# A change to a kernel

A Trainium2 kernel in raw Bass. Each change is traced through the code before it is run; then its result is given, and at the end why.

## The inputs

From the reference program:

~~~python
kernel_name = 'mk_xattn_ffn_d1_seqx_r8_d59c8d'
~~~

The reference program's inputs, by name, type and shape:

~~~text
x: float32 [64, 64, 256]
ctx_1024: float32 [64, 64, 128]
fside_BxSx2_0: float32 [64, 64, 2]
L0_xattn_Wq: float32 [256, 256]
L0_xattn_Wkv: float32 [128, 512]
L0_xattn_Wout: float32 [256, 256]
L0_xattn_bout: float32 [256]
L0_ffn_Wg: float32 [8, 256]
L0_ffn_W1: float32 [8, 176, 256]
L0_ffn_W2: float32 [8, 176, 256]
L0_ffn_W3: float32 [8, 256, 176]
~~~

## The kernel

This version passes the check below. Parts that the changes do not touch are left out, as marked.

~~~python
import math
from contextlib import ExitStack
import numpy as np
import concourse.bass as bass
from concourse import mybir
P = 128
ALU = mybir.AluOpType
ACT = mybir.ActivationFunctionType
F32 = mybir.dt.float32
BF16 = mybir.dt.bfloat16
I32 = mybir.dt.int32
U32 = mybir.dt.uint32
AX_X = mybir.AxisListType.X
MAGIC = 1.5 * 2.0 ** 23
EPS = 1e-5
class Turn:
    def __init__(self, i, c, u=2):
        self.i, self.c, self.u = i, c, u
    def plus(self, d):
        return Turn(self.i, self.c + d, self.u)
    def times(self, m, d=0):
        return self.i * (self.u * m) + (self.c * m + d)
    @property
    def n(self):
        return self.times(1)
    def slot(self, ring):
        return self.c % ring
    def round(self, ring):
        return self.i * (self.u // ring) + self.c // ring
    @property
    def par(self):
        return self.slot(2)
    @property
    def half(self):
        return self.round(2)
    def within(self, end):
        return not isinstance(self.i, int) or 0 <= self.n < end
def xattn_ffn_kernel(nc, x, ctx_in, pos, Wq, Wkv, Wout, bout, Wg, W1, W2, W3, out):
    B, N, D = x.shape
    CD = ctx_in.shape[2]
    E, H, _ = W1.shape
    TOKENS = B * N
    T = TOKENS // P
    KC = D // P
    HEADS, HD = 32, 8
    GH = 8
    G = HEADS // GH
    GW = GH * HD
    SCALE = float(np.float32(1.0) / np.sqrt(np.float32(HD)))
# ... lines 50 to 52 left out
    RC = TOKENS + P
    NBLK = 2 * TOKENS // P + E - 1
    SPARE = E - 1
    RW = D + 1
# ... lines 57 to 61 left out
    pos_rows = pos.rearrange("b n c -> (b n) c").rearrange("(t p) c -> p t c", p=P)
    routed = nc.dram_tensor("routed_rows", (E * RC + SPARE * P, RW), F32, kind="Internal").ap()
    results = nc.dram_tensor("result_rows", (2 * TOKENS, D), F32, kind="Internal").ap()
    with ExitStack() as es:
        def sb(name, shape, dt=F32):
            return es.enter_context(nc.sbuf_tensor(name, shape, dt))
        def sem(name):
            return es.enter_context(nc.semaphore(name))
# ... lines 70 to 87 left out
        kT = sb("kT", [P, 2, G, N])
        qbd = sb("qbd", [P, 2, G, P])
        km = sb("km", [P, 2, G, GH, N])
# ... lines 91 to 94 left out
        pT = sb("pT", [P, G, 512])
# ... lines 96 to 115 left out
        pos_sb = sb("pos_sb", [P, T, 2])
        ang = sb("ang", [P, 2, T, 2, 2])
        turns = sb("turns", [P, 2 * T * 4])
        cos_t = sb("cos_t", [P, T, 4])
        sin_t = sb("sin_t", [P, T, 2, 4])
# ... lines 121 to 125 left out
        pad_row = sb("pad_row", [P, RW])
        wq_raw = sb("wq_raw", [P, KC, D])
        wkv_raw = sb("wkv_raw", [P, 2 * D])
        wq_p = sb("wq_p", [P, KC, D])
        wk_p = sb("wk_p", [P, D])
        wv_p = sb("wv_p", [P, 2, P])
        wout_sb = sb("wout_sb", [P, KC, D])
        wg_raw = sb("wg_raw", [E, D])
        wgT = sb("wgT", [P, KC, E])
        w1a = sb("w1a", [P, E, D])
        w1b = sb("w1b", [H - P, E, D])
        w12T = sb("w12T", [P, E, KC, 2 * H])
        w3_raw = sb("w3_raw", [P, KC, E, H])
        w3T = sb("w3T", [HA, E, 2, D])
        cntf = sb("cntf", [1, E])
        nblk = sb("nblk", [1, E])
        nblk2 = sb("nblk2", [1, E])
        skip = sb("skip", [1, E])
        blk_end = sb("blk_end", [1, E])
        onesrow = sb("onesrow", [1, E])
        jrow_i = sb("jrow_i", [1, NBLK], I32)
        jrow = sb("jrow", [1, NBLK])
        ended = sb("ended", [1, NBLK, E])
        ended_n = sb("ended_n", [1, NBLK, E])
        blk_exp = sb("blk_exp", [1, NBLK])
        blk_first = sb("blk_first", [1, NBLK])
        blk_row = sb("blk_row", [1, NBLK])
        cnt_i = sb("cnt_i", [1, E], I32)
        exp_i = sb("exp_i", [1, NBLK], I32)
        row_i = sb("row_i", [1, NBLK], I32)
        RB = 4
        xb = sb("xb", [P, RB, RW])
        xbT = sb("xbT", [P, 2, D])
        act_h = sb("act_h", [P, 2, H])
        gated = sb("gated", [P, 2, H])
        blk_dest = sb("blk_dest", [P, RB], I32)
        wdiff = sb("wdiff", [P, T])
# ... lines 163 to 168 stand in the diff
        wf3_in = sem("wf3_in")
        in_tile = [sem("in_even"), sem("in_odd")]
        pool_const = sem("pool_const")
        pool_step = sem("pool_step")
        dve_const = sem("dve_const")
        dve_step = sem("dve_step")
        rope_tables = sem("rope_tables")
        wt_done = sem("wt_done")
        waits_over = sem("waits_over")
        wt_sb = [sem("wt_sb_even"), sem("wt_sb_odd")]
        stats1_done, mv1_done, rstd1_done, xn_done, xb_done = (
            sem(s) for s in ("stats1_done", "mv1_done", "rstd1_done", "xn_done", "xb_done"))
        eps1_done, eps2_done = sem("eps1_done"), sem("eps2_done")
        xT_done, xT_sb, qk_done, v_done, v_sb = (sem(s) for s in ("xT_done", "xT_sb", "qk_done", "v_done", "v_sb"))
        rope_done, rot_done = sem("rope_done"), sem("rot_done")
        kqT_done, kT_sb, qT_sb, km_done = (sem(s) for s in ("kqT_done", "kT_sb", "qT_sb", "km_done"))
        l_done, max_done, shift_done, exp_done, pt_done, pt_sb, pv_done = (
            sem(s) for s in ("l_done", "max_done", "shift_done", "exp_done", "pt_done", "pt_sb", "pv_done"))
        rden_done, norm_done, out_done, x1_done = (sem(s) for s in ("rden_done", "norm_done", "out_done", "x1_done"))
        stats2_done, mv2_done, rstd2_done, x2n_done = (
            sem(s) for s in ("stats2_done", "mv2_done", "rstd2_done", "x2n_done"))
        x2c_done = sem("x2c_done")
        x2T_done, x2T_sb, gate_done, top_done, rank_done, rank_read, slot_done = (
            sem(s) for s in ("x2T_done", "x2T_sb", "gate_done", "top_done", "rank_done", "rank_read", "slot_done"))
        route_step = sem("route_step")
# ... lines 194 to 201 stand in the diff
                             "y_done", "y_copied"))
        y_out = [sem(f"y_out{n}") for n in range(RB)]
        dest_done = sem("dest_done")
        wdiff_done, wexp_done, wtop_done = sem("wdiff_done"), sem("wexp_done"), sem("wtop_done")
        wg_done, wg_sb, w3_zero = sem("wg_done"), sem("wg_sb"), sem("w3_zero")
# ... lines 207 to 213 stand in the diff
        w2a = km[:, 0].rearrange("p g h k -> p (g h k)").rearrange("p (e d) -> p e d", e=E)
        w2b = km[0:H - P, 1].rearrange("p g h k -> p (g h k)").rearrange("p (e d) -> p e d", e=E)
        y_in = km[:].rearrange("p u g (b h) k -> p (u g) (b h k)", b=2).rearrange(
            "p (v k) (a d) -> p v k a d", k=2, d=D)
        o_sb = pT[:].rearrange("p v (a d) -> p v a d", a=2)
        y_half = rope_a[:].rearrange("p (a d) -> p a d", a=2)
        y_sb = shifted[:].rearrange("p a (b d) -> p (a b) d", b=2)
        hT = rope_b[0:HA].rearrange("p (a c t) -> p a c t", a=2, c=2)
        def weight_bank(n):
            if n < E * KC:
                return 1, n // KC, n % KC
            if n < E * KC + E:
                return 3, n - E * KC, 0
            n -= E * KC + E
            return 2, n // KC, n % KC
        def weight_copy(n):
            kind, e, c = weight_bank(n)
            ps = wt_banks[n % 4]
            if kind == 3:
# ... lines 233 to 238 stand in the diff
            k = (t.c - T) * 4 + slot
            return range(k * NWT // 12, (k + 1) * NWT // 12)
        block = es.enter_context(nc.Block())
        def apart(eng):
            eng.sem_inc(waits_over, 1)
        def wait_past(eng, semaphore, value):
            if not (isinstance(value, int) and value <= 0):
                eng.wait_ge(semaphore, value)
        def pipeline(eng, body):
            def do(stage, t, *args):
                if t.within(T):
                    stage(t, *args)
            for c in range(-4, 5):
                body(do, Turn(0, c))
            with eng.Fori(2, (T - 6) // 2) as i:
                body(do, Turn(i, 1))
                body(do, Turn(i, 2))
            for c in range(T - 5, T + 3):
                body(do, Turn(0, c))
        def blocks(eng, body, before, after, prepare=None):
            def do(stage, b):
                if b.within(NBLK):
                    stage(b)
            for c in range(-before, 7):
                body(do, Turn(0, c, 4))
            with eng.Fori(1, (NBLK - 7) // 4) as i:
                if prepare:
                    prepare(i)
                for c in range(3, 7):
# ... lines 268 to 273 stand in the diff
        def _(sp):
            def load_tile(t):
                wait_past(sp, xb_done, t.n - 1)
                apart(sp)
                wait_past(sp, xT_done, t.n - 1)
                apart(sp)
# ... lines 280 to 291 stand in the diff
                sp.dma_start(w3_raw[:, c], W3[:, c * P:(c + 1) * P, :].rearrange("e p h -> p e h")).then_inc(wf3_in, 16)
            sp.wait_ge(pool_const, N_POOL_CONST)
# ... lines 294 to 313 stand in the diff
            def load_block(b):
                wait_past(sp, bT_done, b.n - RB + 1)
                apart(sp)
                wait_past(sp, dest_done, b.n - RB + 1)
                apart(sp)
                row = sp.value_load(row_i[0:1, bass.ds(b.n, 1)], min_val=0, max_val=E * RC + (SPARE - 1) * P)
                sp.dma_start(xb[:, b.slot(RB), :], routed[bass.ds(row, P), :]).then_inc(blk_in[b.slot(RB)], 16)
            blocks(sp, lambda do, b: do(load_block, b), 0, 0)
            for n in range(RB):
                sp.wait_ge(y_out[n], 16 * ((NBLK - n + RB - 1) // RB))
            back = results.rearrange("(k r) d -> k r d", k=2)
            def load_results(i, u):
                for k in range(2):
                    r0 = i * (8 * P) + u * 2 * P
                    sp.dma_start(y_in[:, u, k], back[k, bass.ds(r0, 2 * P), :].rearrange("(a p) d -> p a d", p=P))\
                        .then_inc(y_back[u], 16)
            for u in range(4):
                load_results(0, u)
            with sp.Fori(1, T // 8) as i:
                for u in range(4):
                    sp.wait_ge(o_done, i * 8 + (2 * u - 6))
                    apart(sp)
                    load_results(i, u)
        @block.gpsimd
        def _(pool):
            nc.gpsimd.memset(minus_half[:], -0.5).then_inc(pool_const, 1)
# ... lines 340 to 342 left out
            nc.gpsimd.memset(pad_row[:], 0.0).then_inc(pool_step, 1)
# ... lines 344 to 353 left out
            nc.gpsimd.iota(dest_i[:], [[P, T], [TOKENS, 2]], base=0, channel_multiplier=1).then_inc(pool_const, 1)
            nc.gpsimd.iota(iota_ei[:], [[1, E]], base=0, channel_multiplier=0).then_inc(pool_const, 1)
            nc.gpsimd.iota(jrow_i[:], [[1, NBLK]], base=0, channel_multiplier=0).then_inc(pool_const, 1)
            nc.gpsimd.memset(pad_row[:, D:RW], float(NOWHERE)).then_inc(pool_const, 1)
            nc.gpsimd.memset(onesrow[:], 1.0).then_inc(pool_const, 1)
            def rstd_of_x(t):
# ... lines 360 to 362 left out
                nc.gpsimd.tensor_scalar(var_eps1[:], mv1[:, t.par, 1:2], EPS, None, ALU.add).then_inc(eps1_done, 1)
# ... lines 364 to 367 left out
            def rstd_of_x1(t):
# ... lines 369 to 371 left out
                nc.gpsimd.tensor_scalar(var_eps2[:], mv2[:, t.par, 1:2], EPS, None, ALU.add).then_inc(eps2_done, 1)
# ... lines 373 to 376 left out
            def normalise_x(t):
# ... lines 378 to 380 left out
                nc.gpsimd.tensor_scalar(xn[:, t.par, :], x_sb[:, t.par, :], mv1[:, t.par, 0:1],
                                        rstd1[:, t.par:t.par + 1], ALU.subtract, ALU.mult).then_inc(xn_done, 1)
            def add_bias(t):
                pool.wait_ge(w_in, 16 * N_W)
                nc.gpsimd.tensor_tensor(xres[:, bass.ds(t.n, 1), :].rearrange("p a d -> p (a d)"),
                                        x_sb[:, t.par, :], bout_sb[:], ALU.add).then_inc(xb_done, 1)
            def rotate(t):
                pool.wait_ge(rope_done, t.n + 1)
                wait_past(pool, kqT_done, t.n)
                nc.gpsimd.tensor_tensor(rot[:], rope_a[:], rope_b[:], ALU.add).then_inc(rot_done, 1)
            def mask_keys(t, first):
                pool.wait_ge(kT_sb, t.n + 1)
                wait_past(pool, l_done, t.times(G, -G))
                for g in range(first, first + 2):
                    nc.gpsimd.tensor_tensor(km[:, t.par, g], kT[:, t.par, g].unsqueeze(1).broadcast_to([P, GH, N]),
                                            mask[:].unsqueeze(2).broadcast_to([P, GH, N]), ALU.mult)\
                        .then_inc(km_done, 1)
            def scatter(t):
# ... lines 399 to 401 left out
                for k in range(2):
                    nc.gpsimd.indirect_dma_start(
                        routed[:, :], bass.IndirectOffsetOnAxis(ap=slots[:, t.par, k:k + 1], axis=0),
                        xs[:, t.par, k, :], None).then_inc(scattered[t.par], 16)
            pool.wait_ge(dve_const, N_DVE_CONST)
# ... lines 407 to 422 left out
            def store_block(b):
                pool.wait_ge(y_copied, b.n + 1)
                pool.wait_ge(dest_done, b.n + 1)
                apart(pool)
                nc.gpsimd.indirect_dma_start(
                    results[:, :], bass.IndirectOffsetOnAxis(ap=blk_dest[:, b.slot(RB):b.slot(RB) + 1], axis=0),
                    y_sb[:, b.slot(RB), :], None, bounds_check=2 * TOKENS - 1, oob_is_err=False)\
                    .then_inc(y_out[b.slot(RB)], 16)
            pool.wait_ge(wt_sb[0], NWT // 2)
            pool.wait_ge(wt_sb[1], NWT // 2)
            nc.gpsimd.memset(w3T[0:OVER, :, 1, :], 0.0).then_inc(w3_zero, 1)
            def ffn_body(do, b):
                do(take_dest, b)
                do(store_block, b.plus(-2))
            blocks(pool, ffn_body, 0, 2)
        @block.vector
        def _(dve):
            V = nc.vector
            def stats_of_x(t):
                dve.wait_ge(in_tile[t.par], t.half * 32 + 32)
                wait_past(dve, mv1_done, t.n)
                apart(dve)
                V.bn_stats(stats[:, 0, :], x_sb[:, t.par, :]).then_inc(stats1_done, 1)
            def mean_of_x(t):
                dve.wait_ge(stats1_done, t.n + 1)
                wait_past(dve, xn_done, t.n - 1)
                apart(dve)
# ... lines 450 to 455 stand in the diff
                                ps_qk[:].rearrange("p (s c) -> p s c", c=4),
                                cos.unsqueeze(1).broadcast_to([P, P, 4]), ALU.mult)
                for i in range(2):
                    sn = sin_t[:, bass.ds(t.n, 1), i, :].rearrange("p a c -> p (a c)")
                    o = rope_b[:].rearrange("p (s i h c) -> p s i h c", s=2 * G, i=2, c=4)[:, :, i]
                    q = ps_qk[:].rearrange("p (s i h c) -> p s i h c", s=2 * G, i=2, c=4)[:, :, 1 - i]
                    ins = V.tensor_tensor(o, q, sn.unsqueeze(1).unsqueeze(1).broadcast_to([P, 2 * G, GH, 4]), ALU.mult)
                ins.then_inc(rope_done, 1)
            def grouped_logits(g):
                return ps_l[g % 2][:].rearrange("p (h k) -> p h k", k=N)
            def peak(t, g):
                dve.wait_ge(l_done, t.times(G, g + 1))
                wait_past(dve, shift_done, t.times(G, g - 1))
                V.tensor_reduce(rowmax[:, g % 2, :], grouped_logits(g), AX_X, ALU.max).then_inc(max_done, 1)
            def shift(t, g):
                dve.wait_ge(max_done, t.times(G, g + 1))
                wait_past(dve, exp_done, t.times(G, g - 1))
                V.tensor_tensor(shifted[:, g % 2, :].rearrange("p (h k) -> p h k", k=N), grouped_logits(g),
                                rowmax[:, g % 2, :].unsqueeze(2).broadcast_to([P, GH, N]), ALU.subtract)\
                    .then_inc(shift_done, 1)
            def invert_sums(t):
                dve.wait_ge(pv_done, t.times(2, 2))
                wait_past(dve, norm_done, t.n)
                V.reciprocal(rden[:], ps_nd[:, D:2 * D]).then_inc(rden_done, 1)
            def normalise_attn(t):
                dve.wait_ge(rden_done, t.n + 1)
                wait_past(dve, out_done, t.n)
                V.tensor_tensor(attnT[:], ps_nd[:, 0:D], rden[:], ALU.mult).then_inc(norm_done, 1)
            def row(t):
                return xres[:, bass.ds(t.n, 1), :].rearrange("p a d -> p (a d)")
            def residual(t):
                dve.wait_ge(out_done, t.n + 1)
                dve.wait_ge(xb_done, t.n + 1)
                V.tensor_tensor(row(t), ps_vo[:, 0:D], row(t), ALU.add).then_inc(x1_done, 1)
# ... lines 490 to 499 left out
            def normalise_x1(t):
# ... lines 501 to 503 left out
                V.tensor_scalar(xs[:, t.par, 0, 0:D], row(t), mv2[:, t.par, 0:1], rstd2[:, t.par:t.par + 1],
                                ALU.subtract, ALU.mult).then_inc(x2n_done, 1)
                V.tensor_copy(xs[:, t.par, :, D:RW],
                              dest[:, bass.ds(t.n, 1), :].rearrange("p a k -> p (a k)").unsqueeze(2))\
# ... lines 508 to 513 left out
            def best_experts(t):
# ... lines 515 to 517 left out
                V.tensor_copy(topv[:, bass.ds(t.n, 1), :].rearrange("p a k -> p (a k)"), top8[:, 0:2])
# ... lines 519 to 522 left out
            def join_choices(t):
                dve.wait_ge(route_step, t.times(4, 3))
                wait_past(dve, rank_done, t.n)
                V.tensor_tensor(chosen[:], onehot[:, 0, :], onehot[:, 1, :], ALU.add).then_inc(top_done, 1)
            def place_tokens(t):
                dve.wait_ge(rank_done, t.n + 1)
                wait_past(dve, chosen_done, t.n)
                V.tensor_tensor(place[:], ps_vo[:, E:2 * E], region[:], ALU.add).then_inc(rank_read, 1)
                V.tensor_tensor(seen[:], seen[:], chosen[:], ALU.add).then_inc(chosen_done, 1)
            def select_places(t):
                dve.wait_ge(rank_read, t.n + 1)
                V.tensor_tensor(place2[:], onehot[:], place[:].unsqueeze(1).broadcast_to([P, 2, E]), ALU.mult)\
                    .then_inc(route_step, 1)
            def set_slots(t):
                dve.wait_ge(route_step, t.times(4, 4))
                with nc.allow_low_precision(reason="sums of one row number and zeros"):
                    V.tensor_reduce(slots[:, t.par, :], place2[:], AX_X, ALU.add).then_inc(slot_done, 1)
            steps = [0]
            def step(ins):
                steps[0] += 1
                ins.then_inc(dve_step, 1)
                dve.wait_ge(dve_step, steps[0])
            V.memset(qbd[:], 0.0).then_inc(dve_const, 1)
            V.memset(vst[:], 0.0).then_inc(dve_const, 1)
            V.memset(seen[:], 0.0).then_inc(dve_const, 1)
            V.memset(ones_bf[:], 1.0).then_inc(dve_const, 1)
            step(V.memset(ones_pair[:], 0.0))
            for par in range(2):
                for h in range(2):
                    ins = V.memset(ones_pair[64 * h:64 * h + 64, par, 16 * par + 8 * h:16 * par + 8 * h + 8], 1.0)
            ins.then_inc(dve_const, 1)
            dve.wait_ge(pool_const, N_POOL_CONST)
            V.tensor_reduce(mask[:], mask32[:].rearrange("p (a h) -> p h a", h=GH), AX_X, ALU.add)\
                .then_inc(dve_const, 1)
            step(V.tensor_copy(iota_e[:], iota_ei[:]))
# ... lines 558 to 581 stand in the diff
                        dve.wait_ge(wt_done, n + 1)
                        into, ps = weight_copy(n)
                        V.tensor_copy(into, ps).then_inc(wt_sb[1], 1)
            def body(do, t):
                do(peak, t, 1)
                do(residual, t.plus(-2))
                do(shift, t, 1)
                do(stats_of_x1, t.plus(-2))
                do(rope, t.plus(2))
                do(mean_of_x1, t.plus(-2))
                weights(t, 0)
                do(peak, t, 2)
                do(shift, t, 2)
                do(invert_sums, t.plus(-1))
                do(normalise_x1, t.plus(-2))
                do(normalise_attn, t.plus(-1))
                weights(t, 1)
                do(peak, t, 3)
                do(shift, t, 3)
                do(best_scores, t.plus(-3))
# ... lines 602 to 607 stand in the diff
                do(join_choices, t.plus(-3))
                do(shift, t.plus(1), 0)
                do(place_tokens, t.plus(-3))
                do(select_places, t.plus(-3))
                do(set_slots, t.plus(-3))
                weights(t, 3)
            pipeline(dve, body)
            dve.wait_ge(cnt_done, 1)
            tabs = [0]
            def tab(ins):
                tabs[0] += 1
                ins.then_inc(tab_step, 1)
                dve.wait_ge(tab_step, tabs[0])
            tab(V.tensor_copy(cntf[:], ps_vo[0:1, 0:E]))
            V.tensor_copy(cnt_i[:], cntf[:]).then_inc(cnt_i_done, 1)
            tab(V.tensor_scalar(nblk[:], cntf[:], 1.0 / P, (P - 1) / P - 0.5 + 0.5 / P, ALU.mult, ALU.add))
            tab(V.tensor_scalar(nblk[:], nblk[:], MAGIC, None, ALU.add))
            tab(V.tensor_scalar(nblk2[:], nblk[:], MAGIC, None, ALU.subtract))
            V.tensor_scalar(skip[:], nblk2[:], -float(P), float(RC), ALU.mult, ALU.add)
            tab(V.tensor_tensor_scan(blk_end[:], onesrow[:], nblk2[:], 0.0, ALU.mult, ALU.add))
            je = [1, NBLK, E]
            tab(V.tensor_tensor(ended[:], jrow[:].unsqueeze(2).broadcast_to(je),
                                blk_end[:].unsqueeze(1).broadcast_to(je), ALU.is_ge))
            tab(V.tensor_tensor(ended_n[:], ended[:], skip[:].unsqueeze(1).broadcast_to(je), ALU.mult))
            tab(V.tensor_reduce(blk_first[:], ended_n[:], AX_X, ALU.add))
            tab(V.scalar_tensor_tensor(blk_row[:], jrow[:], float(P), blk_first[:], ALU.mult, ALU.add))
            V.tensor_copy(row_i[:], blk_row[:]).then_inc(row_done, 1)
            tab(V.tensor_reduce(blk_exp[:], ended[:], AX_X, ALU.add))
            tab(V.tensor_scalar(exp_i[:], blk_exp[:], float(E - 1), None, ALU.min))
            V.tensor_tensor(wdiff[:], topv[:, :, 1], topv[:, :, 0], ALU.subtract).then_inc(wdiff_done, 1)
            dve.wait_ge(wexp_done, 1)
            V.tensor_scalar(wsum[:], wexp[:], 1.0, None, ALU.add).then_inc(wtop_done, 1)
# ... lines 640 to 642 left out
            V.tensor_tensor(wtop[:, 1, :], wexp[:], wtop[:, 0, :], ALU.mult).then_inc(wtop_done, 1)
            def gate(b):
                dve.wait_ge(silu_done, b.n + 1)
                wait_past(dve, hT_done, b.n - 1)
                V.tensor_tensor(gated[:, b.par, :], act_h[:, b.par, :], ps_h[b.par][:, H:2 * H], ALU.mult)\
# ... lines 648 to 662 left out
            def combine(i, u):
                dve.wait_ge(y_back[u], i * 32 + 32)
                wait_past(dve, o_done, i * 8 + 2 * u)
                for a in range(2):
                    t = i * 8 + (2 * u + a)
                    V.scalar_tensor_tensor(y_half[:, a], y_in[:, u, 0, a], wtop[:, 0, bass.ds(t, 1)],
                                           xres[:, bass.ds(t, 1), :].rearrange("p a d -> p (a d)"),
                                           ALU.mult, ALU.add).then_inc(half_done, 1)
                wait_past(dve, o_stored[u], i * 16)
                for a in range(2):
                    t = i * 8 + (2 * u + a)
                    dve.wait_ge(half_done, t + 1)
                    V.scalar_tensor_tensor(o_sb[:, u, a], y_in[:, u, 1, a], wtop[:, 1, bass.ds(t, 1)], y_half[:, a],
                                           ALU.mult, ALU.add).then_inc(o_done, 1)
# ... lines 677 to 682 left out
        def _(act):
            S = nc.scalar
            def copy_xT(t):
                act.wait_ge(xT_done, t.n + 1)
                wait_past(act, v_done, t.n - 1)
                S.activation(xT[:, t.par], ps_tr[:, 0:3 * P], ACT.Copy).then_inc(xT_sb, 1)
            def copy_v(t):
                act.wait_ge(v_done, t.n + 1)
                wait_past(act, pv_done, t.times(2, -2))
                for o in range(2):
                    into = vst[64 * o:64 * o + 64, t.par].rearrange("p (j q) c -> p j q c", q=2)
                    for q in range(2):
                        ins = S.activation(into[:, :, q, 16 * q + 8 * o:16 * q + 8 * o + 8],
                                           ps_vo[64 * o:64 * o + 64, D:2 * D].rearrange(
                                               "p (j q d) -> p j q d", q=2, d=HD)[:, :, q], ACT.Copy)
                ins.then_inc(v_sb, 1)
            def transposed_halves(first):
                for o in range(2):
                    for b in range(2):
                        yield o, b, ps_tr[64 * o:64 * o + 64, first:first + D].rearrange(
                            "p (g b k) -> p g b k", g=G // 2, b=2)[:, :, b]
            def copy_kT(t):
                act.wait_ge(kqT_done, t.n + 1)
                wait_past(act, km_done, t.times(G, -G))
                for o, b, ps in transposed_halves(0):
                    ins = S.activation(kT[64 * b:64 * b + 64, t.par].rearrange("p (g o) k -> p g o k", o=2)[:, :, o],
                                       ps, ACT.Copy)
                ins.then_inc(kT_sb, 1)
            def copy_qT(t):
                act.wait_ge(kqT_done, t.n + 1)
                wait_past(act, l_done, t.times(G, -G))
                for o, b, ps in transposed_halves(D):
                    ins = S.activation(qbd[64 * b:64 * b + 64, t.par, :, 64 * b:64 * b + 64].rearrange(
                        "p (g o) k -> p g o k", o=2)[:, :, o], ps, ACT.Copy)
                ins.then_inc(qT_sb, 1)
            def exponential(t, g):
                act.wait_ge(shift_done, t.times(G, g + 1))
                wait_past(act, pt_done, t.times(G, g - 1))
                S.activation(expd[:, g % 2, :], shifted[:, g % 2, :], ACT.Exp, scale=SCALE).then_inc(exp_done, 1)
            def copy_pT(t, g):
                act.wait_ge(pt_done, t.times(G, g + 1))
                wait_past(act, pv_done, t.times(2, g // 2 - 1))
                S.activation(pT[:, g, :], ps_pt[g % 2][:], ACT.Copy).then_inc(pt_sb, 1)
            def copy_x1n(t):
                act.wait_ge(x2n_done, t.times(2, 1))
                wait_past(act, scattered[t.par], t.half * 32)
                S.activation(xs[:, t.par, 1, 0:D], xs[:, t.par, 0, 0:D], ACT.Copy).then_inc(x2c_done, 1)
            def copy_x2T(t):
                act.wait_ge(x2T_done, t.n + 1)
                wait_past(act, gate_done, t.n)
                S.activation(x2T[:], ps_tr[:, 0:D], ACT.Copy).then_inc(x2T_sb, 1)
            def weights(t, slot):
                for n in banks_of(t, slot):
                    if n % 2 == 0:
# ... lines 737 to 748 stand in the diff
            act.wait_ge(dve_const, N_DVE_CONST)
            def body(do, t):
                do(copy_pT, t, 0)
                do(copy_kT, t.plus(1))
                do(copy_qT, t.plus(1))
                do(exponential, t, 1)
                weights(t, 0)
                do(copy_v, t.plus(1))
# ... lines 757 to 762 stand in the diff
                do(exponential, t, 3)
                do(copy_x2T, t.plus(-2))
                weights(t, 2)
                do(copy_pT, t, 3)
# ... lines 767 to 772 stand in the diff
                act.wait_ge(bT_done, b.n + 1)
                wait_past(act, h_done, b.n - 1)
                S.activation(xbT[:, b.par, :], ps_tr[:, 0:D], ACT.Copy).then_inc(bT_sb, 1)
            def silu(b):
                act.wait_ge(h_done, b.n + 1)
                wait_past(act, gated_done, b.n - 1)
                S.activation(act_h[:, b.par, :], ps_h[b.par][:, 0:H], ACT.Silu).then_inc(silu_done, 1)
            def ffn_body(do, b):
                do(silu, b)
                do(copy_xbT, b.plus(1))
            blocks(act, ffn_body, 1, 0)
            with act.Fori(0, T // 8) as i:
                for u in range(4):
                    act.wait_ge(o_done, i * 8 + (2 * u + 2))
                    act.dma_start(out_rows[bass.ds(i * (8 * P) + u * 2 * P, 2 * P), :].rearrange(
                        "(a p) d -> p a d", p=P), o_sb[:, u]).then_inc(o_stored[u], 16)
            for u in range(4):
                act.wait_ge(o_stored[u], 16 * (T // 8))
        @block.tensor
        def _(pe):
            M = nc.tensor
            def transpose_x(t):
                pe.wait_ge(xn_done, t.n + 1)
                pe.wait_ge(in_tile[t.par], t.half * 32 + 32)
                wait_past(pe, qT_sb, t.n - 1)
                for c in range(KC):
                    M.transpose(ps_tr[:, c * P:(c + 1) * P], xn[:, t.par, c * P:(c + 1) * P], ident[:])
                M.transpose(ps_tr[:, D:D + P], ctx_sb[:, t.par, :], ident[:]).then_inc(xT_done, 1)
            def project_qk(t):
                pe.wait_ge(xT_sb, t.n + 1)
                wait_past(pe, rope_done, t.n)
                for c in range(KC):
                    M.matmul(ps_qk[:, 0:D], xT[:, t.par, c * P:(c + 1) * P], wq_p[:, c, :],
                             start=(c == 0), stop=(c == KC - 1))
                M.matmul(ps_qk[:, D:2 * D], xT[:, t.par, D:D + P], wk_p[:], start=True, stop=True).then_inc(qk_done, 1)
            def project_v(t):
                pe.wait_ge(xT_sb, t.n + 1)
                wait_past(pe, x1_done, t.n - 2)
                for b in range(2):
                    for o in range(2):
                        ins = M.matmul(ps_vo[64 * o:64 * o + 64, D + b * P:D + (b + 1) * P],
                                       xT[:, t.par, D + 64 * b:D + 64 * b + 64], wv_p[:, o, :], start=True, stop=True)
                ins.then_inc(v_done, 1)
            def transpose_kq(t):
# ... lines 817 to 819 left out
                for first, into in ((D, 0), (0, D)):
                    for c in range(KC):
                        ins = M.transpose(ps_tr[:, into + c * P:into + (c + 1) * P],
                                          rot[:, first + c * P:first + (c + 1) * P], ident[:])
                ins.then_inc(kqT_done, 1)
            def logits(t, g):
                pe.wait_ge(km_done, t.times(G, g + 1))
                if g == 0:
                    pe.wait_ge(qT_sb, t.n + 1)
                wait_past(pe, shift_done, t.times(G, g - 1))
                M.matmul(ps_l[g % 2][:], qbd[:, t.par, g, :], km[:, t.par, g].rearrange("p h k -> p (h k)"),
                         start=True, stop=True).then_inc(l_done, 1)
            def transpose_p(t, g):
                pe.wait_ge(exp_done, t.times(G, g + 1))
                wait_past(pe, pt_sb, t.times(G, g - 1))
                for j in range(G):
                    ins = M.transpose(ps_pt[g % 2][:, j * P:(j + 1) * P], expd[:, g % 2, j * P:(j + 1) * P], ident[:])
                ins.then_inc(pt_done, 1)
            def attend(t, c):
                pe.wait_ge(pt_sb, t.times(G, 2 * c + 2))
# ... lines 840 to 855 left out
            def project_out(t):
# ... lines 857 to 859 left out
                for c in range(KC):
                    ins = M.matmul(ps_vo[:, 0:D], attnT[:, c * P:(c + 1) * P], wout_sb[:, c, :],
                                   start=(c == 0), stop=(c == KC - 1))
                ins.then_inc(out_done, 1)
            def transpose_x1(t):
# ... lines 865 to 867 left out
                for c in range(KC):
                    ins = M.transpose(ps_tr[:, c * P:(c + 1) * P], xs[:, t.par, 0, c * P:(c + 1) * P], ident[:])
                ins.then_inc(x2T_done, 1)
            def score(t):
# ... lines 872 to 875 left out
                for c in range(KC):
                    ins = M.matmul(ps_vo[:, 0:E], x2T[:, c * P:(c + 1) * P], wgT[:, c, :],
                                   start=(c == 0), stop=(c == KC - 1))
# ... lines 879 to 884 left out
            def weights(t, slot):
                for n in banks_of(t, slot):
                    kind, e, c = weight_bank(n)
                    if n == 0:
                        pe.wait_ge(shift_done, T * G)
                        pe.wait_ge(pt_sb, T * G)
                        pe.wait_ge(wf1_in, 32)
                    if n == E * KC:
                        pe.wait_ge(wf3_in, 32)
                    if n == E * KC + E:
                        pe.wait_ge(wf2_in, 32)
                    if n >= 4:
                        pe.wait_ge(wt_sb[n % 2], (n - 4) // 2 + 1)
                    ps = wt_banks[n % 4]
                    if kind == 3:
                        for h in range(2):
                            for d in range(KC):
                                ins = M.transpose(ps[0:HA, h * D + d * P:h * D + (d + 1) * P],
                                                  w3_raw[:, d, e, h * HB:h * HB + HA], ident[:])
                    else:
                        wa, wb = (w1a[:], w1b[:]) if kind == 1 else (w2a, w2b)
                        M.transpose(ps[:, 0:P], wa[:, e, c * P:(c + 1) * P], ident[:])
                        ins = M.transpose(ps[:, P:H], wb[:, e, c * P:(c + 1) * P], ident[0:H - P, 0:H - P])
                    ins.then_inc(wt_done, 1)
            pe.wait_ge(pool_const, N_POOL_CONST)
            pe.wait_ge(w_in, 16 * N_W)
            for c in range(KC):
                ins = M.transpose(ps_nd[:, c * E:(c + 1) * E], wg_raw[:, c * P:(c + 1) * P], ident[0:E, 0:E])
            ins.then_inc(wg_done, 1)
            pe.wait_ge(wg_sb, 1)
            pe.wait_ge(dve_const, N_DVE_CONST)
            def body(do, t):
                do(logits, t, 2)
                do(transpose_p, t, 0)
                do(transpose_kq, t.plus(1))
                do(attend, t.plus(-1), 1)
                weights(t, 0)
                do(logits, t, 3)
                do(project_v, t.plus(1))
                do(transpose_p, t, 1)
                do(transpose_x, t.plus(3))
                weights(t, 1)
                do(logits, t.plus(1), 0)
                do(score, t.plus(-3))
                do(transpose_p, t, 2)
                do(attend, t, 0)
                do(transpose_x1, t.plus(-2))
                weights(t, 2)
                do(logits, t.plus(1), 1)
                do(transpose_p, t, 3)
                do(rank, t.plus(-3))
                do(project_qk, t.plus(3))
                do(project_out, t.plus(-1))
                weights(t, 3)
            pipeline(pe, body)
            pe.wait_ge(chosen_done, T)
            pe.wait_ge(x1_done, T)
            M.matmul(ps_vo[:, 0:E], ones_bf[:], seen[:], start=True, stop=True).then_inc(cnt_done, 1)
            def transpose_block(b):
                pe.wait_ge(blk_in[b.slot(RB)], b.round(RB) * 16 + 16)
                wait_past(pe, bT_sb, b.n)
                for c in range(KC):
                    ins = M.transpose(ps_tr[:, c * P:(c + 1) * P], xb[:, b.slot(RB), c * P:(c + 1) * P], ident[:])
                ins.then_inc(bT_done, 1)
            ahead = [pe.alloc_register(f"expert{n}") for n in range(2 * RB)]
            experts = []
            def load_experts(i):
                pe.load(ahead, exp_i[0:1, bass.ds(i * RB, 2 * RB)])
                experts[:] = [pe.snap(r, min_val=0, max_val=E - 1) for r in ahead]
            def expert_of(b):
                if isinstance(b.i, int):
                    return pe.value_load(exp_i[0:1, b.n:b.n + 1], min_val=0, max_val=E - 1)
                return experts[b.c]
            def hidden(b):
# ... lines 959 to 961 left out
                for c in range(KC):
                    ins = M.matmul(ps_h[b.par][:, 0:2 * H], xbT[:, b.par, c * P:(c + 1) * P],
                                   w12T[:, bass.ds(e, 1), c, :].rearrange("p a h -> p (a h)"),
                                   start=(c == 0), stop=(c == KC - 1))
# ... lines 966 to 972 left out
            def result(b):
# ... lines 974 to 976 left out
                for c in range(2):
                    ins = M.matmul(ps_y[b.par][:, 0:D], hT[:, b.par, c, :],
                                   w3T[:, bass.ds(e, 1), c, :].rearrange("p a d -> p (a d)"),
# ... lines 980 to 1008 left out
~~~

## The check

Each version is built for the chip and then run in the instruction-level simulator with its race detector on. The run must end, and the outputs must be finite and agree with the reference within bounds. A version can fail by a data race, a semaphore race, a deadlock, NaN or inf, wrong values, a read of memory that it has not written, or a refusal by the build. The simulator fills memory that was never written with NaN and refuses most reads of bytes that still belong to an earlier tile. The race detector takes semaphore waits and drains, with what follows from them, as order. Queue order serves between TensorE's matmuls and transposes, except in the row-tile case below; on another engine it does not order a compute instruction's write after an earlier compute instruction's read, whatever the distance. It also counts as data races, when nothing orders them, two engines on one PSUM bank and 32-partition quadrant, reads included; two matmuls from different row tiles of one tiling mode into one bank and quadrant; and two Pool instructions in which different Q7 cores both read or both write the same 16 partitions, the cores being counted from each operand's start partition. A wait on an engine's compute instruction covers its earlier compute instructions. Most reads of SBUF or PSUM bytes last written under another tensor's name are refused, padding included.

## Change 1, to the kernel above

~~~diff
--- before.py
+++ after.py
@@ -163,6 +163,8 @@
         wexp = sb("wexp", [P, T])
         wsum = sb("wsum", [P, T])
         wtop = sb("wtop", [P, 2, T])
+        wqk_in = sem("wqk_in")
+        pos_in = sem("pos_in")
         w_in = sem("w_in")
         wf1_in = sem("wf1_in")
         wf2_in = sem("wf2_in")
@@ -194,8 +196,8 @@
         chosen_done = sem("chosen_done")
         scattered = [sem("scattered_even"), sem("scattered_odd")]
         spare_in = sem("spare_in")
-        cnt_done, cnt_i_done, tab_step, row_done, pad_in = (
-            sem(s) for s in ("cnt_done", "cnt_i_done", "tab_step", "row_done", "pad_in"))
+        cnt_done, cnt_i_done, tab_step, row_done, pad_in, pad2_in = (
+            sem(s) for s in ("cnt_done", "cnt_i_done", "tab_step", "row_done", "pad_in", "pad2_in"))
         blk_in = [sem(f"blk_in{n}") for n in range(RB)]
         bT_done, bT_sb, h_done, silu_done, gated_done, hT_done, hT_sb, y_done, y_copied = (
             sem(s) for s in ("bT_done", "bT_sb", "h_done", "silu_done", "gated_done", "hT_done", "hT_sb",
@@ -207,7 +209,7 @@
         y_back = [sem(f"y_back{n}") for n in range(4)]
         half_done, o_done = sem("half_done"), sem("o_done")
         o_stored = [sem(f"o_stored{n}") for n in range(4)]
-        N_POOL_CONST, N_DVE_CONST, N_W = 9, 13, 6
+        N_POOL_CONST, N_DVE_CONST, N_W = 9, 13, 3
         NWT = E * KC * 2 + E
         wt_banks = [banks[0], banks[1], banks[2], banks[3]]
         ps_h, ps_y, ps_hT = banks[0:2], banks[2:4], banks[4:6]
@@ -233,6 +235,8 @@
                 return w3T[:, e].rearrange("p c d -> p (c d)"), ps[0:HA, 0:2 * D]
             first = 0 if kind == 1 else H
             return w12T[:, e, c, first:first + H], ps[:, 0:H]
+        def is_first(t, ahead):
+            return isinstance(t.i, int) and t.c == -ahead
         def banks_of(t, slot):
             if not isinstance(t.i, int) or t.c < T:
                 return range(0)
@@ -268,6 +272,13 @@
                     body(do, Turn(i, c, 4))
             for c in range(NBLK - 4, NBLK + after):
                 body(do, Turn(0, c, 4))
+        def pad_experts(eng, first, padded):
+            eng.wait_ge(cnt_i_done, 1)
+            counts = [eng.alloc_register(f"count{first + n}") for n in range(E // 2)]
+            eng.load(counts, cnt_i[0:1, first:first + E // 2])
+            for n, reg in enumerate(counts):
+                rows = eng.snap(reg, min_val=0, max_val=TOKENS)
+                eng.dma_start(routed[bass.ds(rows + (first + n) * RC, P), :], pad_row[:]).then_inc(padded, 16)
         def upto(value):
             return min(value, T) if isinstance(value, int) else value
         @block.sync
@@ -280,12 +291,14 @@
                 sp.dma_start(x_sb[:, t.par, :], x_rows[bass.ds(t.times(P), P), :]).then_inc(in_tile[t.par], 16)
                 sp.dma_start(ctx_sb[:, t.par, :], ctx_rows[bass.ds(t.times(P), P), :]).then_inc(in_tile[t.par], 16)
             load_tile(Turn(0, 0))
-            sp.dma_start(wkv_raw[:], Wkv).then_inc(w_in, 16)
-            sp.dma_start(wq_raw[:], Wq.rearrange("(c p) n -> p c n", p=P)).then_inc(w_in, 16)
+            sp.dma_start(wkv_raw[:], Wkv).then_inc(wqk_in, 16)
+            sp.dma_start(wq_raw[:], Wq.rearrange("(c p) n -> p c n", p=P)).then_inc(wqk_in, 16)
             load_tile(Turn(0, 1))
+            sp.dma_start(wg_raw[:], Wg).then_inc(w_in, 16)
             sp.dma_start(bout_sb[:], bout.rearrange("(a n) -> a n", a=1).broadcast_to([P, D])).then_inc(w_in, 16)
             sp.dma_start(wout_sb[:], Wout.rearrange("(c p) n -> p c n", p=P)).then_inc(w_in, 16)
-            sp.dma_start(wg_raw[:], Wg).then_inc(w_in, 16)
+            load_tile(Turn(0, 2))
+            load_tile(Turn(0, 3))
             sp.dma_start(w1a[:], W1[:, 0:P, :].rearrange("e h d -> h e d")).then_inc(wf1_in, 16)
             sp.dma_start(w1b[:], W1[:, P:H, :].rearrange("e h d -> h e d")).then_inc(wf1_in, 16)
             for c in range(KC):
@@ -294,20 +307,16 @@
             for s in range(SPARE):
                 r0 = E * RC + s * P
                 sp.dma_start(routed[r0:r0 + P, :], pad_row[:]).then_inc(spare_in, 16)
-            load_tile(Turn(0, 2))
-            load_tile(Turn(0, 3))
             with sp.Fori(2, T // 2) as i:
                 load_tile(Turn(i, 0))
                 load_tile(Turn(i, 1))
             sp.wait_ge(l_done, T * G)
             sp.dma_start(w2a, W2[:, 0:P, :].rearrange("e h d -> h e d")).then_inc(wf2_in, 16)
             sp.dma_start(w2b, W2[:, P:H, :].rearrange("e h d -> h e d")).then_inc(wf2_in, 16)
-            sp.wait_ge(cnt_i_done, 1)
-            for e in range(E):
-                n_e = sp.value_load(cnt_i[0:1, e:e + 1], min_val=0, max_val=TOKENS)
-                sp.dma_start(routed[bass.ds(n_e + e * RC, P), :], pad_row[:]).then_inc(pad_in, 16)
+            pad_experts(sp, 0, pad_in)
             sp.wait_ge(row_done, 1)
-            sp.wait_ge(pad_in, 16 * E)
+            sp.wait_ge(pad_in, 16 * (E // 2))
+            sp.wait_ge(pad2_in, 16 * (E // 2))
             sp.wait_ge(spare_in, 16 * SPARE)
             for par in range(2):
                 sp.wait_ge(scattered[par], 32 * (T // 2))
@@ -450,6 +459,8 @@
                 V.bn_aggr(mv1[:, t.par, :], stats[:, 0, :]).then_inc(mv1_done, 1)
             def rope(t):
                 dve.wait_ge(qk_done, t.n + 1)
+                if is_first(t, 0):
+                    dve.wait_ge(rope_tables, 4)
                 wait_past(dve, rot_done, t.n)
                 cos = cos_t[:, bass.ds(t.n, 1), :].rearrange("p a c -> p (a c)")
                 V.tensor_tensor(rope_a[:].rearrange("p (s c) -> p s c", c=4),
@@ -558,24 +569,25 @@
             V.tensor_scalar(region[:], iota_e[:], float(RC), None, ALU.mult).then_inc(dve_const, 1)
             V.tensor_copy(jrow[:], jrow_i[:]).then_inc(dve_const, 1)
             V.tensor_copy(dest[:], dest_i[:]).then_inc(dve_const, 1)
-            dve.wait_ge(w_in, 16 * N_W)
-            for c in range(KC):
-                V.tensor_copy(wq_p[:, c].rearrange("p (g i m) -> p g i m", g=G, i=2),
-                              wq_raw[:, c].rearrange("p (g m i) -> p g i m", g=G, i=2)).then_inc(dve_const, 1)
-            V.tensor_copy(wk_p[:].rearrange("p (g i m) -> p g i m", g=G, i=2),
-                          wkv_raw[:, 0:D].rearrange("p (g m i) -> p g i m", g=G, i=2)).then_inc(dve_const, 1)
-            V.tensor_copy(wv_p[:].rearrange("p o (h d) -> p o h d", d=HD),
-                          wkv_raw[:, D:2 * D].rearrange("p (h o d) -> p o h d", o=2, d=HD)).then_inc(dve_const, 1)
-            step(V.tensor_copy(ang[:, 0, :, :, 0], pos_sb[:]))
-            step(V.tensor_scalar(ang[:, 0, :, :, 1], pos_sb[:], 10000.0 ** -0.5, None, ALU.mult))
-            step(V.tensor_scalar(ang[:, 1], ang[:, 0], math.pi / 2, None, ALU.add))
-            af = ang[:].rearrange("p a t c h -> p (a t c h)")
-            step(V.tensor_scalar(turns[:], af, 1 / (2 * math.pi), MAGIC, ALU.mult, ALU.add))
-            step(V.tensor_scalar(turns[:], turns[:], MAGIC, None, ALU.subtract))
-            step(V.scalar_tensor_tensor(af, turns[:], -6.28125, af, ALU.mult, ALU.add))
-            step(V.scalar_tensor_tensor(af, turns[:], -(2 * math.pi - 6.28125), af, ALU.mult, ALU.add))
-            V.tensor_scalar(af, af, 3.1415925, -3.1415925, ALU.min, ALU.max).then_inc(rope_tables, 1)
-            dve.wait_ge(rope_tables, 4)
+            def prepare():
+                dve.wait_ge(wqk_in, 32)
+                for c in range(KC):
+                    V.tensor_copy(wq_p[:, c].rearrange("p (g i m) -> p g i m", g=G, i=2),
+                                  wq_raw[:, c].rearrange("p (g m i) -> p g i m", g=G, i=2)).then_inc(dve_const, 1)
+                V.tensor_copy(wk_p[:].rearrange("p (g i m) -> p g i m", g=G, i=2),
+                              wkv_raw[:, 0:D].rearrange("p (g m i) -> p g i m", g=G, i=2)).then_inc(dve_const, 1)
+                V.tensor_copy(wv_p[:].rearrange("p o (h d) -> p o h d", d=HD),
+                              wkv_raw[:, D:2 * D].rearrange("p (h o d) -> p o h d", o=2, d=HD)).then_inc(dve_const, 1)
+                dve.wait_ge(pos_in, 16)
+                step(V.tensor_copy(ang[:, 0, :, :, 0], pos_sb[:]))
+                step(V.tensor_scalar(ang[:, 0, :, :, 1], pos_sb[:], 10000.0 ** -0.5, None, ALU.mult))
+                step(V.tensor_scalar(ang[:, 1], ang[:, 0], math.pi / 2, None, ALU.add))
+                af = ang[:].rearrange("p a t c h -> p (a t c h)")
+                step(V.tensor_scalar(turns[:], af, 1 / (2 * math.pi), MAGIC, ALU.mult, ALU.add))
+                step(V.tensor_scalar(turns[:], turns[:], MAGIC, None, ALU.subtract))
+                step(V.scalar_tensor_tensor(af, turns[:], -6.28125, af, ALU.mult, ALU.add))
+                step(V.scalar_tensor_tensor(af, turns[:], -(2 * math.pi - 6.28125), af, ALU.mult, ALU.add))
+                V.tensor_scalar(af, af, 3.1415925, -3.1415925, ALU.min, ALU.max).then_inc(rope_tables, 1)
             def weights(t, slot):
                 for n in banks_of(t, slot):
                     if n % 2 == 1:
@@ -602,6 +614,8 @@
                 do(stats_of_x, t.plus(4))
                 do(best_experts, t.plus(-3))
                 do(mean_of_x, t.plus(4))
+                if is_first(t, 4):
+                    prepare()
                 do(mark_choices, t.plus(-3))
                 weights(t, 2)
                 do(peak, t.plus(1), 0)
@@ -737,12 +751,14 @@
                         act.wait_ge(wt_done, n + 1)
                         into, ps = weight_copy(n)
                         S.activation(into, ps, ACT.Copy).then_inc(wt_sb[0], 1)
-            act.dma_start(pos_sb[:], pos_rows).then_inc(w_in, 16)
-            act.wait_ge(rope_tables, 1)
-            af = ang[:].rearrange("p a t c h -> p a t (c h)")
-            S.activation(sin_t[:, :, 0, :], af[:, 0], ACT.Sin, scale=-1.0).then_inc(rope_tables, 1)
-            S.activation(sin_t[:, :, 1, :], af[:, 0], ACT.Sin).then_inc(rope_tables, 1)
-            S.activation(cos_t[:], af[:, 1], ACT.Sin).then_inc(rope_tables, 1)
+            def sines():
+                act.wait_ge(rope_tables, 1)
+                af = ang[:].rearrange("p a t c h -> p a t (c h)")
+                S.activation(sin_t[:, :, 0, :], af[:, 0], ACT.Sin, scale=-1.0).then_inc(rope_tables, 1)
+                S.activation(sin_t[:, :, 1, :], af[:, 0], ACT.Sin).then_inc(rope_tables, 1)
+                S.activation(cos_t[:], af[:, 1], ACT.Sin).then_inc(rope_tables, 1)
+            act.wait_ge(wqk_in, 16)
+            act.dma_start(pos_sb[:], pos_rows).then_inc(pos_in, 16)
             act.wait_ge(wg_done, 1)
             S.activation(wgT[:], ps_nd[:, 0:KC * E].rearrange("p (c e) -> p c e", c=KC), ACT.Copy)\
                 .then_inc(wg_sb, 1)
@@ -757,6 +773,8 @@
                 do(copy_pT, t, 1)
                 do(exponential, t, 2)
                 do(copy_xT, t.plus(3))
+                if is_first(t, 3):
+                    sines()
                 weights(t, 1)
                 do(copy_pT, t, 2)
                 do(copy_x1n, t.plus(-2))
@@ -767,6 +785,7 @@
                 do(exponential, t.plus(1), 0)
                 weights(t, 3)
             pipeline(act, body)
+            pad_experts(act, E // 2, pad2_in)
             act.wait_ge(wdiff_done, 1)
             S.activation(wexp[:], wdiff[:], ACT.Exp).then_inc(wexp_done, 1)
             def copy_xbT(b):
~~~

### Trace

1. Hunks in order.
- New semaphores `wqk_in`, `pos_in`, `pad2_in`.
- `N_W` 6 to 3; `N_DVE_CONST` stays 13.
- `is_first(t, ahead)` tests for `t.c == -ahead` with an int `t.i`.
- `pad_experts(eng, first, padded)` loads E//2 counts into registers and issues E//2 pad DMAs.
- SP: wkv and wq now raise `wqk_in`; wg moves up; tiles 2 and 3 load before w1, w3 and the spare pads.
- SP: pads experts 0..E/2-1, then waits `pad_in` and `pad2_in`.
- DVE: `rope` waits `rope_tables` 4 at tile 0; weight permutation and angles move into `prepare()`, called at c = -4 after `mean_of_x`.
- ACT: `sines()` at c = -3; the pos load waits `wqk_in` 16 and raises `pos_in`; ACT pads the upper experts.

2. Sizes. `HEADS, HD = 32, 8` gives D = 256, KC = 2. The view of `km[:, 0]` as (e d) needs 4*8*64 = 2048 = E*256 with N = 64 (four heads' columns of 512 per g over GH 8), so E = 8.

3. `w_in` count. SP raises it for wg, bout and wout: 3*16 = 48. Waiters are PE and `add_bias`, both with `16 * N_W` = 48. No wait on it remains in DVE. Full count, exact.

4. `dve_const` count. Before the body: qbd, vst, seen, ones_bf = 4, ones_pair 5, mask 6, region 7, jrow 8, dest 9. `prepare()`: wq_p twice 11, wk_p 12, wv_p 13. PE, Pool and ACT wait for 13 before their pipelines. Does DVE reach `prepare()` without any of them? At c = -4 only `t.plus(4)` stages are within range: `stats_of_x(0)` waits `in_tile[0]` 32, from the first SP load; `mean_of_x(0)` waits `stats1_done` 1. Neither needs another engine's pipeline. Then `prepare()` waits `wqk_in` 32 (SP, unconditional) and `pos_in` 16 (ACT, before its `wg_done` wait). It reaches 13.

5. How often do the first-turn hooks fire? `pipeline` gives c = -4..4 with i = 0, then register turns, then c = T-5 and up. `t.c == -4` holds once, `-3` once. For `rope(t.plus(2))`, `t.c == 0` holds in the body at c = -2. The `steps` counter rises at build time by one per unlooped step, so `dve_step` waits stay exact.

6. Sine tables. ACT at c = -3: `copy_xT(0)`, then `sines()`, waiting `rope_tables` 1. Only DVE's last angle instruction can raise it from 0, since the three ACT increments follow the wait. DVE waits for 4 at c = -2 before reading `cos_t` and `sin_t`; later tiles come behind that wait on the same engine. PE's `project_qk(0)` at c = -3 needs only `xT_sb` 1, which ACT gives before `sines()`. No cycle.

7. Moved tile loads. `load_tile(2)` waits `xb_done` 1 and `xT_done` 1. `add_bias(0)` needs `w_in` 48, whose three DMAs are issued before it. `transpose_x(0)` needs `xn_done` 1 and the constants, available by step 4. `load_tile(3)` waits for 2 of each: `transpose_x(1)` at c = -2 follows `project_qk(0)`. DVE at c = -2 runs `rope(0)`, then `stats_of_x(2)` on tile 2, which is already issued. w1 is read only by the late weight banks behind `wf1_in` 32. The Pool body order is in left-out lines, but it consumed the same tiles in the same order. No cycle is visible.

8. Pads. SP and ACT both wait `cnt_i_done` 1 before `eng.load`. `pad_row` is written by Pool; DVE waited for `pool_const` 9 before `cnt_i`, so ACT's reads follow. Expert e covers rows e*RC + n_e up to at most e*RC + TOKENS + P = (e+1)*RC, apart from the other experts' rows and from the scattered rows below n_e. SP waits 64 on `pad_in` and 64 on `pad2_in`, each the full sum of four DMAs. ACT then waits `wdiff_done`, which DVE raises without needing the pads. `eng.load` into a register list already serves in `load_experts`. This closes.

9. The pos load: `act.wait_ge(wqk_in, 16)`. Who raises `wqk_in`? `sp.dma_start(wkv_raw[:], Wkv).then_inc(wqk_in, 16)` and, directly behind it, `sp.dma_start(wq_raw[:], ...).then_inc(wqk_in, 16)`. SP has no wait between them, so both are in flight with 32 increments in total. Does 16 identify one of them? The Trainium skill's DMA page says each participating engine posts its own +1 and completion is not FIFO per issuing engine; two DMAs in flight on one semaphore can fill each other's count. So 16 can be met by all of wkv, all of wq, or 9 of one and 7 of the other. That is exactly a wait that different increments can meet.

10. Does the lack of a data dependency rescue it? The DMA behind the wait writes `pos_sb` from `pos_rows` and touches neither raw weight buffer, so the values are right whichever increments arrive. The check however names semaphore races separately from data races. Are there other partial waits over DMA increments? `in_tile` waits at multiples of 32 for both loads of a tile, `scattered` likewise at 32 per pair, `wf1_in`, `wf2_in` and `wf3_in` at 32, `y_back[u]` at 32, `blk_in` and `o_stored` one semaphore per slot. All are full sums of what is in flight. For `in_tile[0]`, tile 2's pair is issued only after `xT_done` 1, behind the wait for tile 0's 32. The new wait at 16 of 32 is the only one short of its set.

11. Position in time. The wait sits at ACT's start, ahead of the first pipeline turn, and nothing on another engine orders wkv's completion before wq's. It is therefore met before any later fault could be.

12. Weighing. Constants, tables, moved tile loads and split pads close on their counts. Left standing is ACT's wait on half of a two-DMA semaphore. It cannot spoil values or hang, so the expected failure is the race detector's report on `wqk_in`. A pass would need the detector to take DMAs of one queue as finishing in order, or to ignore a wait that guards no data.

Verdict before the run: it fails with a semaphore race (chance of passing: 21 in 100).

### Result

The version failed with a semaphore race.

~~~text
SemaphoreRace: Activation (I-2867) waits for semaphore $100 wqk_in >= 16, which can be met by SP (I-56) (incremented it to 16) and also by SP (I-57) (incremented it to 32): on hardware the wait may pass after either.
~~~

## Trying a fix

Step 9 found this: Activation's I-2867 is the `wqk_in` wait for 16, and SP's I-56 and I-57 are the wkv and wq loads bringing it to 16 and 32. Only 32 identifies a completed set. Waiting for 32 keeps the position load behind the weight loads without another semaphore.

~~~diff
--- before.py
+++ after.py
@@ -758,5 +758,5 @@
                 S.activation(sin_t[:, :, 1, :], af[:, 0], ACT.Sin).then_inc(rope_tables, 1)
                 S.activation(cos_t[:], af[:, 1], ACT.Sin).then_inc(rope_tables, 1)
-            act.wait_ge(wqk_in, 16)
+            act.wait_ge(wqk_in, 32)
             act.dma_start(pos_sb[:], pos_rows).then_inc(pos_in, 16)
             act.wait_ge(wg_done, 1)
~~~

Two loads raise `wqk_in`, each by 16, so 32 needs both and no other increment can stand in. SP issues both without a wait, so the position load still starts and DVE still gets `pos_in` 16 inside `prepare()`. No count or buffer changes. The remaining risk is a fault that the early stop hid, in the moved tile loads or the split pads; the left-out Pool lines limit certainty there. Chance of passing: 88 in 100.

The patched version passed the check.

The pass confirms that waiting for 32 ends the race, and that the rest of the change passes beside it; the patched version was not run on a chip. The patch adds more order than needed: the position load reads neither weight buffer, yet ACT now waits for both weight loads before it issues that load. No other printed wait needs mending.

## Why change 1 failed

A wait for a count that DMAs in flight raise is safe from another DMA's increment that it did not count only if that increment is ordered after the wait or after the increments it counted. The wq load's increments have neither order towards the wkv load's, since both loads are in flight together; the reason is the DMA page rule that step 9 cites. Before the change ACT issued the position load with no wait in front, on `w_in`, and DVE waited for all six loads with `16 * N_W` = 96.

Only the checker objects, as the code shows. The wait guarded a load of `pos_sb` from `pos_rows`, which touches neither raw weight buffer. DVE waits for 32 on `wqk_in` before the weights and for 16 on `pos_in` before the angles. The failing version was not run on a chip.

The trace in hindsight. The forecast was right, and by the true cause. Step 9 decided it, and step 10 then showed that no data depends on which load came first. In step 2 the words "four heads' columns of 512 per g" are wrong: there are four groups g, each with 512 columns from eight heads; the product 2048 and E = 8 stand. Recounted: `w_in` 3*16 = 48, `dve_const` 9 + 4 = 13, pads 4*16 = 64 per engine. Step 10's "the only one short of its set" and step 7's clearance of the Pool order rest partly on left-out lines. The patched version changes nothing but the threshold and passes the check, which bears both out. The doubt in step 12, whether a wait that guards no data is still reported, is settled too: it is.

To carry over. When a change adds a wait on a semaphore that several DMAs in flight raise, compare its threshold with their full sum. Unless the increments beyond the threshold are ordered after the wait or after the increments that it counts, a partial threshold is reported as a semaphore race, even if it serves only to delay an unrelated load.
